# A change to a kernel

A Trainium2 kernel in raw Bass. Each change is traced through the code before it is run; then its result is given, and at the end why.

## The inputs

From the reference program:

~~~python
kernel_name = 'mk_gnn_ffn_d2_gnn_r8_1fa3ff'
~~~

The reference program's inputs, by name, type and shape:

~~~text
x: float32 [3750, 512]
src: int32 [60000]
dst: int32 [60000]
edge_type_8: int32 [60000]
edge_weight: float32 [60000]
L0_gnn_Wfc: float32 [8, 64, 512]
L0_gnn_Wa: float32 [8, 128]
L0_gnn_w1: float32 [256, 512]
L0_gnn_b1: float32 [256]
L0_gnn_w2: float32 [512, 256]
L0_gnn_b2: float32 [512]
L0_gnn_ln_g: float32 [512]
L0_gnn_ln_b: float32 [512]
L0_ffn_gate_weight: float32 [512, 16]
L0_ffn_w1: float32 [16, 512, 512]
L0_ffn_b1: float32 [16, 512]
L0_ffn_w2: float32 [16, 512, 512]
L0_ffn_b2: float32 [16, 512]
L1_gnn_W: float32 [512, 512]
L1_gnn_a_src: float32 [8, 64]
L1_gnn_a_dst: float32 [8, 64]
L1_gnn_et_emb: float32 [8, 8]
L1_gnn_ln_gamma: float32 [512]
L1_gnn_ln_beta: float32 [512]
L1_ffn_Wr: float32 [8, 512]
L1_ffn_br: float32 [8]
L1_ffn_W1: float32 [8, 512, 256]
L1_ffn_b1: float32 [8, 256]
L1_ffn_W2: float32 [8, 256, 512]
L1_ffn_b2: float32 [8, 512]
~~~

## The kernel

This version passes the check below. Parts that the changes do not touch are left out, as marked.

~~~python
from contextlib import ExitStack
import concourse.bass as bass
from concourse import mybir
F32 = mybir.dt.float32
BF16 = mybir.dt.bfloat16
I32 = mybir.dt.int32
ALU = mybir.AluOpType
ACT = mybir.ActivationFunctionType
AX = mybir.AxisListType.X
P = 128
N = 3750
D = 512
KC = D // P
NT = -(-N // P)
NPAD = NT * P
H, DH = 8, 64
E = 60000
CH = 16
GE = 256
J = GE // P
GC = 15
CL = GC * GE
EPAD = CH * CL
NG = EPAD // GE
NGR = -(-E // GE)
SB = 2 * GE
TBLK = 5
HD = D // 2
GS = GC - 2 * TBLK
SBT = 6
LEAD = 4
DR = 5
PICKS = CH * TBLK
PICKS_BEFORE = (3, 0)
TURNS_AT = ({**{22 + 3 * n: ("d", n) for n in range(GC - 1)}, 72: ("d", GC - 1), **{m: ("g", i) for i, m in enumerate((4, 9, 14, 38, 54))}},
            {**{4 + 4 * n: ("d", n) for n in range(GC - 1)}, 78: ("d", GC - 1), **{m: ("g", i) for i, m in enumerate((2, 7, 21, 37, 53))}})
OH = 4
HT = NT // 2
STEPS = NGR + NT - 1
# ... lines 40 to 48 stand in the diff
AHEAD = 3
PAD_DST = NPAD - 1
EPS = 1e-5
BIG = 1.0e30
TB = 3
NB = NT // TB
BT = TB * P
DFF0 = 256
E0 = 16
CAP = N // E0 * 2
Q0 = 4
PQ = CAP // Q0
# ... lines 61 to 63 left out
CB = 6
NEVER = 9999.0
assert TBLK * 2 + GS == GC and all(len(a) == GC + GS for a in TURNS_AT) and HT * H <= P and HT * 2 == NT
assert NT % TB == 0 and MT % TB == 0 and NT % CB == 0 and OS <= MS < HEAD and J == 2 and PQ * Q0 == CAP and NG >= NGR and P * CH * GC * J == EPAD
class Chain:
    def __init__(self, eng, sem):
        self.eng, self.sem, self.base, self.k, self.i, self.per = eng, sem, 0, 0, None, 0
# ... lines 71 to 82 left out
def wait_here(eng, sem, value, passed):
    eng.wait_ge(sem, value)
    eng.sem_inc(passed, 1)
def bcast_last(ap, n):
    return ap.unsqueeze(len(ap.shape)).to_broadcast([*ap.shape, n])
class Core:
    pass
def setup(k):
    nc = k.nc
    with ExitStack() as ctx:
        sem = lambda n: nc.alloc_semaphore(name="setup_" + n)
# ... lines 94 to 102 left out
        with nc.Block() as block:
            @block.gpsimd
            def _(pool):
                chain = Chain(pool, pool_chain)
                g = nc.gpsimd
                iota = lambda out, pattern, base=0, up=0: g.iota(out, pattern=pattern, base=base, channel_multiplier=up, allow_small_or_imprecise_dtypes=True)
                g.iota(gate_i[:, :], pattern=[[0, 1]], base=0, channel_multiplier=1)
                iota(k.steps[:, :], [[1, STEPS]])
                iota(k.node[:, :], [[P, NT]], up=1)
                iota(q7[:, :], [[0, CH], [1, H]])
                iota(spread_at[:, :], [[1, HT * H + P]], base=-HT * H)
                g.memset(one_i[:, :], 1)
                chain(g.iota(shifts[:, :], pattern=[[-1, 30]], base=29, channel_multiplier=0))
                pool.sem_inc(consts_ready, 1)
# ... lines 117 to 124 left out
            def _(dve):
# ... lines 126 to 128 left out
                v.memset(k.zero_bf[:, :], 0.0)
                dve.wait_ge(consts_ready, 1)
                v.tensor_single_scalar(pmod_i[:, 0:1], gate_i[:, :], H - 1, ALU.bitwise_and)
                chain(v.tensor_single_scalar(pmod_i[:, 1:2], gate_i[:, :], 3, ALU.logical_shift_right))
                v.tensor_copy(k.iota_bf[:, :], k.iota)
                v.tensor_copy(k.pid[:, :], gate_i[:, :])
                v.tensor_copy(k.lanes[:, 0:1], gate_i[:, :])
                v.tensor_scalar(k.lanes[:, 1:2], k.node[:, 0:1], float(P), None, ALU.add)
                v.tensor_tensor(k.bits[:, :], one_i[:, :], shifts[:, :], ALU.logical_shift_left)
                v.tensor_scalar(k.valid[:, :], k.node[:, :], float(N), None, ALU.is_lt)
                chain(v.tensor_copy(pmod[:, :], pmod_i[:, :]))
                v.tensor_scalar(k.spread[:, :], spread_at[:, :], pmod[:, 0:1], None, ALU.is_equal)
                v.tensor_copy(k.kind[:, :], pmod[:, 0:1])
                v.tensor_copy(k.half_tile[:, 0:1], pmod[:, 1:2])
                v.tensor_scalar(k.half_tile[:, 1:2], pmod[:, 1:2], float(HT), None, ALU.add)
                v.tensor_scalar(k.head_sel[:, :], k.iota[:, 0:H], pmod[:, 0:1], None, ALU.is_equal)
                v.tensor_scalar(k.head_sel_t[:, :], q7[0:H, :], k.pid[0:H, 0:1], None, ALU.is_equal)
                v.tensor_scalar(k.chunk_sel[:, 1:CH + 1], k.iota[:, 0:CH], pmod[:, 1:2], None, ALU.is_equal)
def normalise(k, out, t):
    return k.nc.vector.tensor_scalar(out, k.x[:, t, :], k.mv[:, t, 0:1], k.rstd[:, bass.ds(t, 1)], ALU.subtract, ALU.mult)
def front(k, name, layer, I, w_dram, a_src_dram, a_dst_dram):
    nc = k.nc
    slope = 0.01 if layer == 0 else 0.2
    with ExitStack() as ctx:
        sem = lambda n: nc.alloc_semaphore(name=name + n)
# ... lines 154 to 157 left out
        spread_out = k.alpha
        wide = sb("wide", [P, CL + 2], F32)
# ... lines 160 to 170 left out
        ck, cmp, freed, steps_f = (k.alpha[:, n * STEPS:(n + 1) * STEPS] for n in range(4))
        steps_i = k.alpha[:, 4 * STEPS:6 * STEPS].bitcast(I32).rearrange("p (a n) -> p a n", a=2)
        kt, kg, g256 = k.alpha[:, 6 * STEPS:6 * STEPS + NT], k.alpha[:, 6 * STEPS + NT:6 * STEPS + 2 * NT], k.alpha[:, 7 * STEPS:8 * STEPS]
# ... lines 174 to 182 left out
        hn_t = lambda c, at: (k.alpha[:, at] if c == KC - 1 else edge[:, c, at])
# ... lines 184 to 235 left out
        with nc.Block() as block:
            @block.sync
            def _(sp):
                def load_x(b):
                    rows = I["x"] if layer == 0 else k.x_rows
                    last = NT // SBT - 1
                    full = SBT - 1 if layer == 0 and b == last else SBT
                    sp.dma_start(k.x[:, b * SBT:b * SBT + full, :],
                                 rows[b * SBT * P:(b * SBT + full) * P, :].rearrange("(t p) d -> p t d", p=P)).then_inc(x_loaded[b], 16)
                    if layer == 0 and b == last:
# ... lines 246 to 262 left out
                for c in range(CH):
                    rows = slice(c * H, (c + 1) * H)
                    if layer == 0:
                        sp.dma_start(wide[rows, :].bitcast(I32), I["dst_list"][c * CL:(c + 1) * CL + 2].partition_broadcast(H)).then_inc(wide_loaded, 16)
                    else:
                        sp.dma_start(wide[rows, 0:CL], I["weight_list"][c * CL:(c + 1) * CL].partition_broadcast(H)).then_inc(wide_loaded, 16)
# ... lines 269 to 305 left out
            def _(pool):
                def pick(i):
                    for j in range(J):
                        for c in range(CH):
# ... lines 310 to 313 left out
                            pool.indirect_dma_start(picked[:, at:at + H], None, k.src_scores[:, :],
                                                    bass.IndirectOffsetOnAxis(k.src_chunks[:, n:n + 1], 0)).then_inc(gathered[i * J + j], 16)
# ... lines 316 to 328 left out
                for n in range(NT):
                    if n % 8 == 4:
                        pool.wait_ge(scattered, 16 * n)
                    pool.indirect_dma_start(k.first_scores[:, :], bass.IndirectOffsetOnAxis(k.first_edge[:, n:n + 1], 0),
# ... lines 333 to 338 left out
            def _(dve):
# ... lines 340 to 385 left out
                dst = wide[:, :].bitcast(I32)
                def make_bounds(step):
                    if step == 0:
                        dve.wait_ge(wide_loaded, 16 * CH)
                        chain(v.tensor_tensor(bounds[:, PREV, :], dst[:, 0:CL], dst[:, 1:CL + 1], ALU.is_equal))
                    elif step == 1:
                        chain(v.tensor_tensor(bounds[:, NEXT, :], dst[:, 2:CL + 2], dst[:, 1:CL + 1], ALU.is_equal))
# ... lines 393 to 398 left out
                def count_ends(t):
                    chain(v.tensor_scalar(cmp[:, 0:NGR - 1], g256[:, 0:NGR - 1], incl[:, t:t + 1], 0.0, ALU.is_lt, ALU.add, accum_out=kt[:, t:t + 1]))
                def count_steps(t):
                    v.scalar_tensor_tensor(freed[0:1, 0:NGR], k.steps[0:1, 0:NGR], kg[0:1, t:t + 1], freed[0:1, 0:NGR], ALU.is_ge, ALU.add)
                    chain(v.scalar_tensor_tensor(ck, k.steps[:, :], kt[:, t:t + 1], ck, ALU.is_gt, ALU.add))
                if layer == 0:
# ... lines 405 to 407 left out
                    v.tensor_scalar(upper, src_i, float(HT * P), None, ALU.is_ge)
                    chain(v.tensor_single_scalar(part_i[:, 1, :], src_i, 7, ALU.logical_shift_right))
                    v.scalar_tensor_tensor(split[:, 0, :], upper, float(P), part_i[:, 0, :], ALU.mult, ALU.add)
                    chain(v.scalar_tensor_tensor(split[:, 1, :], upper, -float(HT), part_i[:, 1, :], ALU.mult, ALU.add))
                    dve.sem_inc(parts_ready, 1)
                    v.tensor_single_scalar(part_i[:, 0, :], dst_i, P - 1, ALU.bitwise_and)
                    chain(v.tensor_single_scalar(part_i[:, 1, :], dst_i, 7, ALU.logical_shift_right))
                    chain(v.tensor_copy(lo_hi, part_i))
                    lanes = k.ps[7][:, 0:P]
                    chain(v.tensor_copy(lanes, k.iota))
                    for b in range(NOH):
# ... lines 419 to 421 left out
                        v.tensor_tensor(oh_lo[:, b % 2], bcast_last(lo_hi[:, 0, at], P), lanes.unsqueeze(1).to_broadcast([P, TO, P]), ALU.is_equal)
                        v.tensor_tensor(oh_hi[:, b % 2], bcast_last(lo_hi[:, 1, at], NT), lanes[:, 0:NT].unsqueeze(1).to_broadcast([P, TO, NT]),
                                        ALU.is_equal).then_inc(onehots_made, 1)
                    dve.wait_ge(onehots_used, NOH)
                    chain(v.tensor_copy(hist, k.ps[5][:, 0:NT]))
                    dve.sem_inc(hist_ready, 1)
                    v.tensor_scalar(empty, hist, 0.0, None, ALU.is_equal)
                    v.tensor_scalar(dump, k.node[:, :], float(EPAD), None, ALU.add)
# ... lines 430 to 438 left out
                    dve.sem_inc(first_ready, 1)
                else:
                    dve.wait_ge(kinds_loaded, 16 * CH + 16)
                    v.tensor_tensor(by_kind[:, :, :], et[:, :].unsqueeze(1).to_broadcast([P, CH, H]), bcast_last(k.chunk_sel[:, 1:CH + 1], H), ALU.mult)
                    chain(v.tensor_scalar(e[:, :], e[:, :].bitcast(I32), k.kind[:, 0:1], None, ALU.is_equal))
                    dve.sem_inc(kinds_ready, 1)
                    dve.wait_ge(wide_loaded, 16 * CH)
                    for m in range(MP):
                        at = piece(m)
                        dve.wait_ge(kinds_spread, m + 1)
                        v.scalar_tensor_tensor(wide[:, at], k.ps[5 + m % 2][:, 0:at.stop - at.start], 1.0, wide[:, at], ALU.add, ALU.mult).then_inc(mod_read, 1)
# ... lines 450 to 452 left out
                if layer == 0:
                    v.memset(ck, 0.0)
                    v.tensor_scalar(freed, k.steps[:, :], 3.0, None, ALU.add)
                    chain(v.tensor_scalar(g256, k.steps[:, :], float(GE), float(GE), ALU.mult, ALU.add))
                for m in range(PICKS + 1):
# ... lines 458 to 466 left out
                    if m < PICKS:
# ... lines 468 to 472 left out
                        for half in range(2):
                            ins = v.tensor_scalar(onehot[:, m % OH, half, :], row_slots[c % 2][:, 0, b * SB:(b + 1) * SB], k.lanes[:, half:half + 1], None, ALU.is_equal)
                        ins.then_inc(onehot_ready, 1)
                    if m >= 1:
                        c, b, u = (m - 1) // TBLK, (m - 1) % TBLK, (m - 1) % 2
                        if b == 0:
                            dve.wait_ge(tiles_loaded[c % 2], c // 2 * 16 + 16)
                        if m >= 3:
                            dve.wait_ge(block_done, m - 2)
                        dve.wait_ge(selected, m)
                        v.scalar_tensor_tensor(masked[0:HT * H, u, :], row_slots[c % 2][0:HT * H, 1, b * SB:(b + 1) * SB], k.half_tile[0:HT * H, 0:1],
# ... lines 484 to 497 stand in the diff
                    pe.wait_ge(hn_ready, n + 1)
                    if n >= 2:
                        pe.wait_ge(hn_t_ready, n - 1)
                    for c in range(KC):
                        mm = nc.tensor.transpose(k.ps[n % 2][:, c * P:(c + 1) * P], hn[:, n % 2, c * P:(c + 1) * P], k.ident[:, :])
                    mm.then_inc(hn_turned, 1)
                def score(g):
                    tiles = group_tiles(g)
                    pe.wait_ge(hn_t_ready, tiles[-1] + 1)
                    if g >= 2:
                        pe.wait_ge(s_taken, g - 1)
# ... lines 509 to 577 left out
                for m in range(PICKS + 1):
                    if m < PICKS:
# ... lines 580 to 582 left out
                        for part in range(3):
                            for half in range(2):
                                mm = nc.tensor.matmul(k.ps[5 + m % 2][0:HT * H, :], parts[:, part, half, :], onehot[:, m % OH, half, :],
                                                      start=(part == 0 and half == 0), stop=(part == 2 and half == 1))
# ... lines 587 to 596 left out
            def _(act):
# ... lines 598 to 604 left out
                def take_scores(g):
# ... lines 606 to 611 left out
                    nc.scalar.copy(s_t[:, g % 2, 0:w_], k.ps[2 + g % 2][0:2 * H, 0:w_]).then_inc(s_taken, 1)
                root(0)
                root(1)
                for n in range(NT):
# ... lines 616 to 620 left out
                    nc.scalar.copy(edge[:, :, at], turned_x[:, 0:KC - 1, :])
                    nc.scalar.copy(k.alpha[:, at], turned_x[:, KC - 1, :]).then_inc(hn_t_ready, 1)
# ... lines 623 to 626 left out
                for n in range(NT):
# ... lines 628 to 632 left out
                    nc.scalar.copy(z[:, n % 2, :], k.ps[3 + n % 2][:, :]).then_inc(z_copied, 1)
# ... lines 634 to 638 left out
                for m, (kind, n) in enumerate(turn_order):
# ... lines 640 to 645 left out
                    nc.scalar.copy(out, k.ps[0][:, 0:GE]).then_inc(turn_copied, 1)
                    if kind == "d" and n + DR < GC:
                        load_dst(n + DR)
                for b in range(TBLK):
                    act.wait_ge(block_done, (CH - 1) * TBLK + b + 1)
                    nc.scalar.copy(e[:, b * SB:(b + 1) * SB], sums[b])
# ... lines 652 to 654 left out
        av = k.alpha[:, :].rearrange("p (c g j h) -> p c g j h", c=CH, g=GC, j=J)
        TURNS = GC * J
        TR = PT
        with nc.Block() as block:
# ... lines 659 to 662 left out
            def _(dve):
# ... lines 664 to 696 left out
                if layer == 1:
                    chain(v.tensor_tensor(e[:, :], e[:, :], wide[:, 0:CL], ALU.mult))
# ... lines 699 to 733 left out
def aggregate(k, name, layer):
    nc = k.nc
    with ExitStack() as ctx:
        sem = lambda n: nc.alloc_semaphore(name=name + n)
        sb = lambda n, s, d: ctx.enter_context(nc.sbuf_tensor(name + n, s, d))
        zg = sb("zg", [P, SLOTS, J, D], F32)
        msg = sb("msg", [P, MS, J * 2, HW], F32)
        onehot = sb("onehot", [P, OS - 1, J, P], F32)
        spare = [a[:, :, :].rearrange("p t h -> p (t h)")[:, 0:P] for a in (k.s_src, k.s_dst)]
        lanes_of = lambda m, j: onehot[:, m, j, :] if m < OS - 1 else spare[j]
        prepared, msg_ready, summed, evicted, cleared, chain_sem = (
# ... lines 745 to 769 stand in the diff
                prepare(0)
                prepare(1)
                for n in range(STEPS):
                    evict(n)
# ... lines 774 to 780 stand in the diff
                for g in range(NGR):
                    r = g % SLOTS
                    if g >= SLOTS:
                        pool.wait_ge(slot_free, g - SLOTS + 1)
                    for j in range(J):
                        n = g * J + j
                        if n >= IN_FLIGHT:
                            f, i = divmod(n - IN_FLIGHT, J)
                            pool.wait_ge(gathered[f % SLOTS][i], (f // SLOTS + 1) * 16)
                        pool.indirect_dma_start(zg[:, r, j, :], None, k.z_rows[:, :],
                                                bass.IndirectOffsetOnAxis(k.src_groups[:, n:n + 1], 0)).then_inc(gathered[r][j], 16)
            @block.sync
            def _(sp):
                def free(n):
                    steps = sp.value_load(k.group_freed[0:1, n:n + 1], min_val=3, max_val=STEPS + 2)
                    sp.wait_ge(msg_ready, steps)
                    sp.sem_inc(slot_free, 1)
                for g in range(NGR):
                    for j in range(J):
                        sp.wait_ge(gathered[g % SLOTS][j], (g // SLOTS + 1) * 16)
                    sp.sem_inc(group_ready, 1)
                    if AHEAD <= g < AHEAD + NGR - SLOTS:
                        free(g - AHEAD)
# ... lines 804 to 824 stand in the diff
                inv = k.den_inv[:, :].rearrange("p (u h) -> p u h", h=H // 2)
                if layer == 0:
                    chain(v.tensor_scalar(inv, den, 1e-30, None, ALU.max))
                else:
                    chain(v.tensor_scalar(inv, den, 1e-10, None, ALU.add))
# ... lines 830 to 839 stand in the diff
                pe.sem_inc(summed, HEAD)
# ... lines 841 to 854 stand in the diff
    return a.rearrange("p t (a n) -> p (t a) n", a=2)
def tile_moments(k, chain, mv, stat, src):
    v = k.nc.vector
    for j in range(TB):
        ins = v.bn_stats(stat[:, j, :], src[:, j, :])
    chain(ins)
    for j in range(TB):
        ins = v.bn_aggr(mv[:, j, :], stat[:, j, :])
    return ins
def add_branch(k, dve, chain, n, res, mv, std, std_ready, gain, offset):
    v = k.nc.vector
# ... lines 866 to 885 left out
def renorm(k, act, n, xn, shift, x_ready, xn_ready):
    act.wait_ge(x_ready, n + 1)
    for j in range(TB):
        t = n * TB + j
        ins = k.nc.scalar.activation(xn[:, j, :], k.x[:, t, :], ACT.Identity, bias=shift[:, t:t + 1], scale=k.rstd[:, t:t + 1])
    ins.then_inc(xn_ready, 1)
def finish_layer0(k, I):
    nc = k.nc
    name = "fin0_"
    with ExitStack() as ctx:
        sem = lambda n: nc.alloc_semaphore(name=name + n)
# ... lines 897 to 907 left out
        room = k.alpha[:, :]
# ... lines 909 to 922 left out
        with nc.Block() as block:
# ... lines 924 to 940 left out
            def _(dve):
                v = nc.vector
                chain = Chain(dve, chain_sem)
                def divide(n):
                    a = node_sums(k, n * TB, TB).rearrange("p u (h d) -> p u h d", d=DH)
                    inv = k.den_inv[:, n * (TB * H):(n + 1) * (TB * H)].rearrange("p (u h) -> p u h", h=H // 2)
                    v.tensor_tensor(a, a, bcast_last(inv, DH), ALU.mult).then_inc(g_ready, 1)
# ... lines 948 to 953 left out
                def receive(n):
                    a = node_sums(k, n * TB, TB)
                    dve.wait_ge(y_turned, n * TB + TB)
                    chain(v.tensor_tensor(res.rearrange("p t (a n) -> p t a n", a=2), a.rearrange("p (t a) n -> p t a n", a=2),
                                          rowp[:, 0, :].rearrange("p (a n) -> p a n", a=2).unsqueeze(1).to_broadcast([P, TB, 2, HD]), ALU.add))
# ... lines 959 to 984 left out
            def _(act):
                chain = Chain(act, act_chain)
                def norm(n):
                    for j in range(TB):
                        t = n * TB + j
                        ins = nc.scalar.activation(hn[:, n % 2, j, :], k.x[:, t, :], ACT.Identity, bias=shift1[:, t:t + 1], scale=k.rstd[:, t:t + 1])
                    ins.then_inc(hn_ready, 1)
                def expo(n):
                    act.wait_ge(g_ready, n + 1)
                    chain(nc.scalar.activation(halves(ex[:, :, :]), node_sums(k, n * TB, TB), ACT.Relu, scale=-1.0))
                    nc.scalar.activation(ex[:, :, :], ex[:, :, :], ACT.Exp, scale=-1.0).then_inc(ex_ready, 1)
                def take(turned, n, out, at):
                    for j in range(TB):
                        act.wait_ge(turned, n * TB + (j + 1))
                        nc.scalar.copy(out[:, :, j * P:(j + 1) * P], k.ps[(at + j) % 2][:, :].rearrange("p (c n) -> p c n", c=KC)).then_inc(turn_copied, 1)
# ... lines 1000 to 1100 left out
def finish_layer1(k, I):
    nc = k.nc
    name = "fin1_"
    with ExitStack() as ctx:
        sem = lambda n: nc.alloc_semaphore(name=name + n)
# ... lines 1106 to 1110 left out
        x_t = k.alpha[:, 0:KC * BT].rearrange("p (c n) -> p c n", c=KC)
        zeros = k.alpha[:, KC * BT:KC * BT + D]
# ... lines 1113 to 1122 left out
        with nc.Block() as block:
# ... lines 1124 to 1139 left out
            def _(dve):
# ... lines 1141 to 1143 left out
                dve.sem_inc(shift_ready, 1)
                for n in range(NB):
                    a = node_sums(k, n * TB, TB)
                    heads = a.rearrange("p u (h d) -> p u h d", d=DH)
                    inv = k.den_inv[:, n * (TB * H):(n + 1) * (TB * H)].rearrange("p (u h) -> p u h", h=H // 2)
                    chain(v.tensor_tensor(heads, heads, bcast_last(inv, DH), ALU.mult))
# ... lines 1150 to 1162 left out
            def _(act):
                def norm(n):
                    for j in range(TB):
                        t = n * TB + j
                        ins = nc.scalar.activation(hn[:, n % 2, j, :], k.x[:, t, :], ACT.Identity, bias=shift[:, t:t + 1], scale=k.rstd[:, t:t + 1])
                    ins.then_inc(hn_ready, 1)
                def take(n):
                    if n > 0:
                        act.wait_ge(scored, n)
                    for j in range(TB):
                        act.wait_ge(x_turned, n * TB + (j + 1))
                        nc.scalar.copy(x_t[:, :, j * P:(j + 1) * P], k.ps[j][:, :].rearrange("p (c n) -> p c n", c=KC)).then_inc(turn_copied, 1)
# ... lines 1175 to 1210 left out
def choose_tokens(k, I):
    nc = k.nc
    name = "choose_"
    with ExitStack() as ctx:
        sem = lambda n: nc.alloc_semaphore(name=name + n)
# ... lines 1216 to 1238 left out
        with nc.Block() as block:
# ... lines 1240 to 1248 left out
            def _(dve):
# ... lines 1250 to 1254 left out
                v.tensor_tensor(logits[:, :, :], logits[:, :, :], bcast_last(red[:, :], E0), ALU.subtract).then_inc(to_act, 1)
# ... lines 1256 to 1262 left out
                chain(v.tensor_tensor(by_expert, logits[:, :, :], bcast_last(red[:, :], E0), ALU.mult))
                chain(v.tensor_tensor(by_expert, by_expert, bcast_last(k.valid[:, :], E0), ALU.mult))
                chain(v.tensor_tensor(by_expert, by_expert, bcast_last(vm1[:, :], E0), ALU.add))
# ... lines 1266 to 1270 left out
                with dve.Fori(0, 15) as b:
                    chain.enter(b, per)
                    bits = step_bits[:, bass.ds(b, 1), :].rearrange("p a d -> p (a d)")
                    low = step_bits[:, bass.ds(b, 1), 0:1].rearrange("p a d -> p (a d)").to_broadcast([P, E0])
                    chain(v.tensor_tensor(cand[:, :, :], thr[:, :].unsqueeze(1).to_broadcast([P, 3, E0]), bcast_last(bits, E0), ALU.bitwise_or))
                    chain(v.tensor_tensor(at_least[:, :, :, :], aff[:, :, :].unsqueeze(1).to_broadcast([P, 3, E0, NT]),
                                          bcast_last(cand[:, :, :].bitcast(F32), NT), ALU.is_ge))
                    chain(v.tensor_reduce(count[:, :, :], at_least[:, :, :, :], AX, ALU.add))
                    dve.sem_inc(to_pe, 1)
                    dve.wait_ge(from_pe, b + 1)
                    chain(v.tensor_scalar(flag[:, :, :], k.ps[0][:, 0:3 * E0].rearrange("p (d e) -> p d e", d=3), float(CAP), None, ALU.is_ge))
# ... lines 1282 to 1285 left out
                level = bcast_last(thr[:, :].bitcast(F32), NT)
                v.tensor_tensor(sel[:, 0, :, :], aff[:, :, :], level, ALU.is_gt)
                chain(v.tensor_tensor(sel[:, 1, :, :], aff[:, :, :], level, ALU.is_equal))
                dve.sem_inc(to_pe, 1)
# ... lines 1290 to 1300 left out
                chain(v.tensor_tensor(incl[:, 1], incl[:, 1], bcast_last(count[:, 0, :], NT), ALU.add))
# ... lines 1302 to 1313 left out
                chain(v.tensor_scalar(tmp_q, pos[:, :, :], float(PQ), None, ALU.is_ge))
                for q in range(2, Q0):
                    chain(v.scalar_tensor_tensor(tmp_q, pos[:, :, :], float(q * PQ), tmp_q, ALU.is_ge, ALU.add))
                v.tensor_tensor(in_quarter[:, :, :, :].rearrange("p e t q -> p (e t) q"), bcast_last(flat(tmp_q), Q0),
                                k.iota[:, 0:Q0].unsqueeze(1).to_broadcast([P, W, Q0]), ALU.is_equal)
                chain(v.scalar_tensor_tensor(place[:, :, :], tmp_q, -float(PQ), pos[:, :, :], ALU.mult, ALU.add))
                v.tensor_tensor(by_quarter[:, :, :, :, :].rearrange("p e t q f -> p (e t) q f"),
                                bcast_last(in_quarter[:, :, :, :].rearrange("p e t q -> p (e t) q"), 5),
# ... lines 1322 to 1337 left out
def experts0(k, I):
# ... lines 1339 to 1342 left out
    with ExitStack() as ctx:
        sem = lambda n: nc.alloc_semaphore(name=name + n)
# ... lines 1345 to 1357 left out
            sem(n) for n in ("chain", "turned", "xg_t_ready", "h_ready", "h_done", "y_ready", "y_done"))
# ... lines 1359 to 1365 left out
        b1_col = lambda e, f: b1[:, :, :].rearrange("p e f -> p (e f)")[:, bass.ds(e * F + f, 1)]
        gate_col = lambda e, q: k.slot_gate[:, :, :].rearrange("p e q -> p (e q)")[:, bass.ds(e * Q0 + q, 1)]
        tokens = k.slot_token[:, :, :].rearrange("p e q -> p (e q)")
        gates = k.slot_gate[:, :, :].rearrange("p e q -> p (e q)")
        with nc.Block() as block:
# ... lines 1371 to 1381 left out
            def _(pool):
                def gather(n, u):
                    wait_here(pool, gather_tok_ready, n + 1, passed)
                    for q in range(Q0):
                        pool.indirect_dma_start(xg[:, u, q, :], None, k.hn_rows[:, :],
                                                bass.IndirectOffsetOnAxis(gather_tok[:, u, q:q + 1], 0)).then_inc(gathered[u], 16)
                def body(i, last):
                    for u in range(U):
                        if not last:
# ... lines 1391 to 1393 left out
                        for q in range(Q0):
                            pool.indirect_dma_start(k.x_rows[:, :], bass.IndirectOffsetOnAxis(add_tok[:, u, q:q + 1], 0),
                                                    y[:, u, q, :], None, compute_op=ALU.add).then_inc(added, 16)
                        pool.wait_ge(added, i * (U * Q0 * 16) + (u + 1) * Q0 * 16)
                        pool.sem_inc(added_all, 1)
# ... lines 1399 to 1404 left out
            def _(dve):
                v = nc.vector
                chain = Chain(dve, chain_sem)
                def place_list(n, b):
                    at = k.place[:, :, :].rearrange("p e t -> p (e t)")[:, bass.ds(n * NT, NT)]
                    v.tensor_tensor(placed[:, b], bcast_last(at, PQ), k.iota_bf[:, 0:PQ].unsqueeze(1).to_broadcast([P, NT, PQ]),
                                    ALU.is_equal).then_inc(placed_ready, 1)
                def read_list(n, b):
                    dve.wait_ge(list_copied, n + 1)
                    at = bass.ds(n * Q0, Q0)
                    v.tensor_tensor(part[:, 1, :], listed[:, b, :, 4], listed[:, b, :, 3], ALU.add)
                    chain(v.scalar_tensor_tensor(part[:, 0, :], listed[:, b, :, 1], float(P), listed[:, b, :, 0], ALU.mult, ALU.add))
                    v.tensor_tensor(gates[:, at], part[:, 1, :], listed[:, b, :, 2], ALU.add)
                    chain(v.tensor_copy(tokens[:, at], part[:, 0, :]))
                def body(i, lists, last):
                    for u in range(U):
# ... lines 1421 to 1425 left out
                        v.tensor_copy(add_tok[:, u, :], tokens[:, bass.ds(e * Q0, Q0)]).then_inc(add_tok_ready, 1)
                        dve.wait_ge(w_loaded[u], i * 48 + 48)
                        for q in range(Q0):
                            dve.wait_ge(y_ready, i * (U * Q0) + (u * Q0 + q + 1))
                            if q == 0 and not last:
                                v.tensor_copy(gather_tok[:, u, :], tokens[:, bass.ds(e * Q0 + U * Q0, Q0)]).then_inc(gather_tok_ready, 1)
# ... lines 1432 to 1435 left out
                dve.sem_inc(added_all, U)
                dve.sem_inc(y_done, U * Q0)
# ... lines 1438 to 1453 left out
            def _(act):
                def take(n):
                    for q in range(Q0):
                        act.wait_ge(turned, n * Q0 + (q + 1))
                        nc.scalar.copy(xg_t[:, :, q * PQ:(q + 1) * PQ],
                                       k.ps[q][:, 0:KC * PQ].rearrange("p (c n) -> p c n", c=KC)).then_inc(xg_t_ready, 1)
                def take_list(n, bank, b):
                    act.wait_ge(list_summed, n + 1)
                    nc.scalar.copy(listed[:, b, :, :].rearrange("p q f -> p (q f)"), k.ps[bank][0:PQ, 0:Q0 * 5]).then_inc(list_copied, 1)
                def body(i, lists, last):
                    for u in range(U):
# ... lines 1465 to 1467 left out
                        if not (last and u == U - 1):
# ... lines 1469 to 1480 left out
            def _(pe):
# ... lines 1482 to 1491 left out
                def sum_list(n, bank, b):
                    pe.wait_ge(placed_ready, n + 1)
                    for t in range(NT):
                        mm = nc.tensor.matmul(k.ps[bank][0:PQ, 0:Q0 * 5], placed[:, b, t, :],
                                              k.by_quarter[:, bass.ds(n, 1), t, :, :].rearrange("p a q f -> p (a q f)"),
                                              start=(t == 0), stop=(t == NT - 1))
                    mm.then_inc(list_summed, 1)
                def body(i, lists, last):
                    for u in range(U):
                        pe.wait_ge(w_loaded[u], i * 48 + 48)
                        pe.wait_ge(xg_t_ready, i * (U * Q0) + (u * Q0 + Q0))
                        if not last:
# ... lines 1504 to 1508 left out
                        if not (last and u == U - 1):
# ... lines 1510 to 1537 left out
def route1(k, I):
    nc = k.nc
    name = "route1_"
    with ExitStack() as ctx:
        sem = lambda n: nc.alloc_semaphore(name=name + n)
# ... lines 1543 to 1576 left out
        with nc.Block() as block:
# ... lines 1578 to 1586 left out
            def _(pool):
                g = nc.gpsimd
                g.iota(tile_at[:, :], pattern=[[P, MT]], base=0, channel_multiplier=0, allow_small_or_imprecise_dtypes=True)
                g.iota(dump[:, :], pattern=[[P, 2]], base=MT * P, channel_multiplier=1, allow_small_or_imprecise_dtypes=True).then_inc(consts, 1)
            @block.vector
            def _(dve):
# ... lines 1593 to 1600 left out
                v.tensor_tensor(lg[:, :, :], lg[:, :, :], bcast_last(red[:, :], E1), ALU.subtract).then_inc(to_act, 1)
# ... lines 1602 to 1604 left out
                chain(v.tensor_tensor(lg[:, :, :], lg[:, :, :], bcast_last(red[:, :], E1), ALU.mult))
# ... lines 1606 to 1616 left out
                v.tensor_tensor(k.weights[:, :, :], top[:, :, 0:2], bcast_last(red[:, :], 2), ALU.mult)
                expert = k.iota[:, 0:E1].unsqueeze(1).to_broadcast([P, NT, E1])
                for s in range(2):
                    ins = v.tensor_tensor(oh[:, s, :, :], expert, bcast_last(top_f[:, s, :], E1), ALU.is_equal)
                chain(ins)
                for s in range(2):
                    ins = v.tensor_tensor(oh[:, s, :, :], oh[:, s, :, :], bcast_last(k.valid[:, :], E1), ALU.mult)
# ... lines 1624 to 1629 left out
                chain(v.tensor_scalar(n_f[:, :], incl[:, :, NT - 1], float(P - 1), None, ALU.add))
                chain(v.tensor_copy(n_i[:, :], n_f[:, :]))
                chain(v.tensor_single_scalar(n_i[:, :], n_i[:, :], 7, ALU.logical_shift_right))
# ... lines 1633 to 1638 left out
                chain(v.tensor_tensor(slot_e[:, :, :].rearrange("p t e -> p e t"), incl[:, :, :], bcast_last(n_f[:, :], NT), ALU.add))
# ... lines 1640 to 1650 left out
                chain(v.tensor_single_scalar(slot_i[:, 1, :], slot_i[:, 1, :], 7, ALU.logical_shift_right))
                chain(v.tensor_copy(slot_bf[:, :, :], slot_i[:, :, :]))
                chain(v.tensor_tensor(high, bcast_last(slot_bf[:, 1, :], MT), k.iota_bf[:, 0:MT].unsqueeze(1).to_broadcast([P, W2, MT]), ALU.is_equal))
# ... lines 1654 to 1657 left out
                dve.sem_inc(named_ready, 1)
                for b in range(PIECES):
# ... lines 1660 to 1662 left out
                    v.tensor_tensor(low[:, b % LOWS, :, :], bcast_last(slot_bf[:, 0, at], P), k.iota_bf[:, :].unsqueeze(1).to_broadcast([P, WB, P]),
                                    ALU.is_equal).then_inc(low_ready, 1)
# ... lines 1665 to 1670 left out
                chain(v.scalar_tensor_tensor(lane_f[:, :], k.ps[2][:, MT:2 * MT], float(P), lane_f[:, :], ALU.mult, ALU.add))
# ... lines 1672 to 1689 left out
def experts1(k, I):
    nc = k.nc
    name = "exp1_"
    with ExitStack() as ctx:
        sem = lambda n: nc.alloc_semaphore(name=name + n)
# ... lines 1695 to 1705 left out
        R = MT // TB
        with nc.Block() as block:
            @block.sync
            def _(sp):
                rows = k.slot_out[0:MT * P].rearrange("(t p) d -> t p d", p=P)
                sp.sem_inc(y_free, TB)
                with sp.Fori(0, R) as i:
# ... lines 1713 to 1716 left out
                    sp.sem_inc(y_free, TB)
            @block.gpsimd
            def _(pool):
                for n in range(MT):
                    if n >= TB:
                        pool.wait_ge(turned, n + 1)
                    pool.indirect_dma_start(xin[:, n % TB, :], None, k.hn_rows[:, :],
                                            bass.IndirectOffsetOnAxis(k.slot_tokens[:, n:n + 1], 0)).then_inc(x_loaded[n % TB], 16)
            @block.vector
            def _(dve):
# ... lines 1727 to 1732 left out
                def body(i, last):
                    expert = [dve.value_load(k.tile_expert[0:1, bass.ds(i * TB + j, 1)], min_val=0, max_val=E1 - 1) for j in range(TB)]
# ... lines 1735 to 1760 left out
            def _(pe):
# ... lines 1762 to 1790 left out
                pe.sem_inc(y_done, TB)
                pe.sem_inc(x_t_ready, TB)
                pe.sem_inc(g_ready, TB)
                pe.sem_inc(turned, TB)
# ... lines 1795 to 1807 left out
def combine1(k, out):
    nc = k.nc
    name = "combine_"
    with ExitStack() as ctx:
        sem = lambda n: nc.alloc_semaphore(name=name + n)
# ... lines 1813 to 1816 left out
        chain_sem = sem("chain")
        gathered = [sem(f"gathered{j}") for j in range(CB)]
        R = NT // CB
        with nc.Block() as block:
# ... lines 1821 to 1836 left out
            def _(pool):
                with pool.Fori(0, R) as i:
                    for j in range(CB):
                        wait_here(pool, idx_ready, i * CB + (j + 1), passed)
                        for s in range(2):
                            pool.indirect_dma_start(yg[:, j, s, :], None, k.slot_out[:, :],
                                                    bass.IndirectOffsetOnAxis(idx[:, j, s:s + 1], 0)).then_inc(gathered[j], 16)
            @block.sync
            def _(sp):
                with sp.Fori(0, R - 1) as i:
                    sp.wait_ge(x_done, i * CB + CB)
                    sp.dma_start(out[0:(R - 1) * CB * P, :].rearrange("(i j p) d -> i p j d", j=CB, p=P)[i],
                                 k.x[:, bass.ds(i * CB, CB), :]).then_inc(stored, 16)
                sp.wait_ge(x_done, NT)
                last = (R - 1) * CB
                sp.dma_start(out[last * P:(NT - 1) * P, :].rearrange("(j p) d -> p j d", p=P), k.x[:, last:NT - 1, :]).then_inc(stored, 16)
                sp.dma_start(out[(NT - 1) * P:N, :], k.x[0:N - (NT - 1) * P, NT - 1, :]).then_inc(stored, 16)
                sp.wait_ge(stored, 16 * (R + 1))
def build(nc, I, out):
    k = Core()
    k.nc = nc
    with ExitStack() as ctx:
        sb = lambda n, s, d: ctx.enter_context(nc.sbuf_tensor(n, s, d))
        k.banks = ctx.enter_context(nc.psum_tensor("bank", [P, 8, 512], F32))
        k.ps = [k.banks[:, b, :] for b in range(8)]
# ... lines 1862 to 1874 left out
        k.before = sb("before", [P, P], F32)
        k.steps = sb("steps", [P, STEPS], F32)
        k.iota = k.steps[:, 0:P]
# ... lines 1878 to 1882 left out
        k.lanes = sb("lanes", [P, 2], F32)
# ... lines 1884 to 1892 left out
        k.step_group = sb("step_group", [1, STEPS + 2], I32)
        k.step_tile = sb("step_tile", [1, LATE + STEPS], I32)
        k.group_freed = sb("group_freed", [1, NGR], I32)
        k.zero_bf = sb("zero_bf", [P, P], BF16)
        k.step_base = sb("step_base", [P, STEPS], F32)
# ... lines 1898 to 1914 left out
        for layer in range(2):
            w, a_src, a_dst = (("L0_gnn_WfcT", "L0_gnn_a_src", "L0_gnn_a_dst"), ("L1_gnn_WT", "L1_gnn_a_src", "L1_gnn_a_dst"))[layer]
            with ExitStack() as gnn:
                k.alpha = gnn.enter_context(nc.sbuf_tensor(f"alpha{layer}", [P, NG * J * H], F32))
                stage(front, f"front{layer}_", layer, I, I[w], I[a_src], I[a_dst])
                k.acc_all = gnn.enter_context(nc.sbuf_tensor(f"acc{layer}", [P, (NT + 1) * 2, HW], F32))
# ... lines 1921 to 1959 left out
    I = {n: nc.dram_tensor("in_" + n, v.shape, mb.dt.from_np(v.dtype), kind="ExternalInput").ap() for n, v in arrays.items()}
# ... lines 1961 to 1964 left out
~~~

## The check

Each version is built for the chip and then run in the instruction-level simulator with its race detector on. The run must end, and the outputs must be finite and agree with the reference within bounds. A version can fail by a data race, a semaphore race, a deadlock, NaN or inf, wrong values, a read of memory that it has not written, or a refusal by the build. The simulator fills memory that was never written with NaN and refuses most reads of bytes that still belong to an earlier tile.

## Change 1, to the kernel above

~~~diff
--- before.py
+++ after.py
@@ -40,9 +40,10 @@
 HEAD = 6
 MS = 4
 OS = 3
-COEF = 3
+SCALE_BLOCK = 16
+SCALE_RING = 64
 SLOTS = 8
-IN_FLIGHT = 2
+IN_FLIGHT = 3
 LATE = 1
 HD = D // 2
 HW = HD + H // 2
@@ -484,14 +485,22 @@
                                                k.ps[5 + u][0:HT * H, :], ALU.is_equal, ALU.mult).then_inc(mask_done, 1)
                 if layer == 0:
                     v.tensor_copy(steps_i[:, 1, :], ck)
-                    v.tensor_scalar(k.step_base[:, :], ck, float(P), None, ALU.mult)
+                    chain(v.tensor_scalar(k.step_base[:, :], ck, float(P), None, ALU.mult))
+                    tile, third, last = steps_i[0:1, 1, :], steps_i[0:1, 0, :], steps_f[0:1, :]
+                    packed = k.step_tile[:, LATE:]
+                    v.tensor_scalar(packed, tile, 512.0, 272.0, ALU.mult, ALU.add)
+                    chain(v.tensor_scalar(third, tile, 43.0, None, ALU.mult))
+                    chain(v.tensor_single_scalar(third, third, 7, ALU.logical_shift_right))
+                    chain(v.scalar_tensor_tensor(third, third, -3.0, tile, ALU.mult, ALU.add))
+                    v.tensor_scalar(last, third, 2.0, None, ALU.is_equal)
+                    chain(v.scalar_tensor_tensor(packed, third, -238.0, packed, ALU.mult, ALU.add))
+                    chain(v.scalar_tensor_tensor(packed, last, 336.0, packed, ALU.mult, ALU.add))
                     chain(v.tensor_tensor(steps_f, k.steps[:, :], ck, ALU.subtract))
                     chain(v.tensor_copy(steps_i[:, 0, :], steps_f))
-                    v.memset(k.step_tile[:, 0:LATE], 0)
+                    v.memset(k.step_tile[:, 0:LATE], 272)
                     v.memset(k.step_group[:, STEPS:], 0)
                     v.tensor_copy(k.group_freed[:, :], freed[0:1, 0:NGR])
-                    v.tensor_copy(k.step_group[:, 0:STEPS], steps_i[0:1, 0, :])
-                    chain(v.tensor_copy(k.step_tile[:, LATE:], steps_i[0:1, 1, :]))
+                    chain(v.tensor_copy(k.step_group[:, 0:STEPS], steps_i[0:1, 0, :]))
             @block.tensor
             def _(pe):
                 def turn(n):
@@ -745,25 +754,23 @@
             sem("prepared"), sem("msg_ready"), sem("summed"), sem("evicted"), sem("cleared"), sem("chain"))
         group_ready, slot_free = sem("group_ready"), sem("slot_free")
         gathered = [[sem(f"gathered{r}_{j}") for j in range(J)] for r in range(SLOTS)]
-        lanes = k.ps[4][:, 0:P]
-        scale = [k.ps[5 + u][:, 0:J * H] for u in range(COEF)]
+        lanes = k.iota[:, :]
+        scales = k.banks[:, 6:8, :].rearrange("p b n -> p (b n)")
+        scales_ready = sem("scales_ready")
         zslots = zg[:, :, :, :].rearrange("p r j d -> p r (j d)")
         with nc.Block() as block:
             @block.scalar
             def _(act):
                 def evict(n):
                     act.wait_ge(evicted, n + 1)
-                    t = act.value_load(k.step_tile[0:1, bass.ds(n, 1)], min_val=0, max_val=NT - 1)
+                    x = act.value_load(k.step_tile[0:1, n:n + 1], min_val=0, max_val=(NT - 1) * 512 + 272)
                     act.wait_ge(summed, n + (HEAD - 1))
-                    nc.scalar.copy(k.acc_all[:, bass.ds(t * 2, 2), :], k.banks[:, bass.ds(((t + 1) & 1) * 2, 2), 0:HW]).then_inc(evicted, 1)
+                    nc.scalar.copy(k.acc_all[:, bass.ds((x >> 9) * 2, 2), :], k.banks[:, bass.ds((x >> 6) & 6, 2), 0:HW]).then_inc(evicted, 1)
                 def prepare(n):
-                    if n >= COEF:
-                        act.wait_ge(msg_ready, n)
                     g = act.value_load(k.step_group[0:1, bass.ds(n, 1)], min_val=0, max_val=NGR - 1)
                     act.wait_ge(summed, n + (HEAD - MS + 1))
                     coef = k.alpha[:, bass.ds(g * (J * H), J * H)]
-                    nc.scalar.copy(msg[:, n % MS, :, HD:HW], coef.rearrange("p (u h) -> p u h", u=J * 2))
-                    nc.scalar.copy(scale[n % COEF], coef).then_inc(prepared, 1)
+                    nc.scalar.copy(msg[:, n % MS, :, HD:HW], coef.rearrange("p (u h) -> p u h", u=J * 2)).then_inc(prepared, 1)
                 act.sem_inc(evicted, 1)
                 act.sem_inc(msg_ready, 2)
                 act.wait_ge(cleared, 1)
@@ -774,7 +781,7 @@
                     prepare(n + 2)
                 evict(STEPS)
                 act.wait_ge(summed, STEPS + HEAD)
-                nc.scalar.copy(k.acc_all[:, NT * 2:, :], k.banks[:, (NT - 1) % 2 * 2:(NT - 1) % 2 * 2 + 2, 0:HW]).then_inc(evicted, 1)
+                nc.scalar.copy(k.acc_all[:, NT * 2:, :], k.banks[:, (NT - 1) % 3 * 2:(NT - 1) % 3 * 2 + 2, 0:HW]).then_inc(evicted, 1)
                 act.wait_ge(evicted, STEPS + 3)
             @block.gpsimd
             def _(pool):
@@ -804,21 +811,27 @@
             @block.vector
             def _(dve):
                 v = nc.vector
-                v.memset(k.banks[:, 0:4, :], 0.0)
-                v.tensor_copy(lanes, k.iota[:, :]).then_inc(cleared, 1)
-                dve.wait_ge(cleared, 1)
+                v.memset(k.banks[:, 0:6, :], 0.0).then_inc(cleared, 1)
+                def load_scales(b):
+                    g, wide = b * SCALE_BLOCK, min(SCALE_BLOCK, NGR - b * SCALE_BLOCK) * J * H
+                    at = g % SCALE_RING * J * H
+                    return v.tensor_copy(scales[:, at:at + wide], k.alpha[:, g * J * H:g * J * H + wide]).then_inc(scales_ready, 1)
+                load_scales(0)
                 for n in range(STEPS):
                     m = n % MS
+                    if n % SCALE_BLOCK == 0 and n < NGR:
+                        dve.wait_ge(scales_ready, n // SCALE_BLOCK + 1)
+                    if n % SCALE_BLOCK == SCALE_BLOCK // 2 and n + SCALE_BLOCK // 2 < NGR:
+                        load_scales(n // SCALE_BLOCK + 1)
                     g = dve.value_load(k.step_group[0:1, n:n + 1], min_val=0, max_val=NGR - 1)
                     dve.wait_ge(summed, n + 1 + HEAD - OS)
                     for j in range(J):
                         v.tensor_scalar(lanes_of(n % OS, j), lanes, k.step_base[:, n:n + 1],
                                         k.dst_groups[:, bass.ds(g * J + j, 1)], ALU.add, ALU.is_equal)
-                    dve.wait_ge(prepared, n + 1)
                     dve.wait_ge(group_ready, g + 1)
                     z = zslots[:, bass.ds(g & (SLOTS - 1), 1), :].rearrange("p a (u h d) -> p (a u) h d", h=H // 2, d=DH)
                     v.tensor_tensor(msg[:, m, :, 0:HD].rearrange("p u (h d) -> p u h d", d=DH), z,
-                                    bcast_last(scale[n % COEF].rearrange("p (u h) -> p u h", u=J * 2), DH), ALU.mult).then_inc(msg_ready, 1)
+                                    bcast_last(scales[:, bass.ds((g & (SCALE_RING - 1)) * (J * H), J * H)].rearrange("p (u h) -> p u h", u=J * 2), DH), ALU.mult).then_inc(msg_ready, 1)
                 chain = Chain(dve, chain_sem)
                 dve.wait_ge(evicted, STEPS + 3)
                 den = k.acc_all[:, 2:, HD:HW]
@@ -830,10 +843,10 @@
                 chain(v.reciprocal(k.den_inv[:, :], k.den_inv[:, :]))
             @block.tensor
             def _(pe):
-                bank = lambda t, half: bass.ds((t & 1) * 2 + half, 1)
-                def open_tile(t):
+                bank = lambda b, half: bass.ds(b + half, 1)
+                def open_tile(b):
                     for half in range(2):
-                        mm = nc.tensor.matmul(k.banks[:, bank(t, half), 510:512].rearrange("p a n -> p (a n)"), k.zero_bf[:, :], k.zero_bf[:, 0:2],
+                        mm = nc.tensor.matmul(k.banks[:, bank(b, half), 510:512].rearrange("p a n -> p (a n)"), k.zero_bf[:, :], k.zero_bf[:, 0:2],
                                               start=True, stop=True, skip_group_check=True)
                     return mm
                 pe.wait_ge(cleared, 1)
@@ -841,14 +854,15 @@
                 open_tile(0)
                 for n in range(STEPS):
                     m = n % MS
-                    t = pe.value_load(k.step_tile[0:1, n + LATE:n + LATE + 1], min_val=0, max_val=NT - 1)
+                    x = pe.value_load(k.step_tile[0:1, n + LATE:n + LATE + 1], min_val=0, max_val=(NT - 1) * 512 + 272)
                     pe.wait_ge(msg_ready, n + 3)
+                    pe.wait_ge(prepared, n + 1)
                     for j in range(J):
                         for half in range(2):
-                            nc.tensor.matmul(k.banks[:, bank(t, half), 0:HW].rearrange("p a n -> p (a n)"), lanes_of(n % OS, j), msg[:, m, j * 2 + half, :],
+                            nc.tensor.matmul(k.banks[:, bank(x & 6, half), 0:HW].rearrange("p a n -> p (a n)"), lanes_of(n % OS, j), msg[:, m, j * 2 + half, :],
                                              start=False, stop=True, skip_group_check=True)
-                    pe.wait_ge(evicted, n + 3)
-                    open_tile(t + 1).then_inc(summed, 1)
+                    pe.wait_ge(evicted, n + 2)
+                    open_tile((x >> 3) & 6).then_inc(summed, 1)
 def node_sums(k, t, n):
     return k.acc_all[:, t * 2 + 2:(t + n) * 2 + 2, 0:HD]
 def halves(a):
~~~

### Trace

1. Hunks in order.
   - Constants: COEF goes; SCALE_BLOCK=16 and SCALE_RING=64 arrive; IN_FLIGHT goes from 2 to 3.
   - Front, layer 0: `step_tile` now holds a packed int, built in `steps_i` row 0, `steps_f` and `k.step_tile`; its LATE entry becomes 272.
   - Aggregate setup: `lanes` moves to `k.iota` in SBUF, `scales` takes PSUM banks 6-7, and semaphore `scales_ready` is new.
   - ACT: `evict` decodes x; `prepare` loses its `msg_ready` wait and its scale copy; the final copy uses `% 3`.
   - DVE: memset covers banks 0-5, `load_scales` is new, and the waits on `cleared` and `prepared` go.
   - PE: banks come from x, a `prepared` wait is added, and the `evicted` wait drops from n+3 to n+2.

2. Packing. x = 512·t + 272 − 238·third + 336·last.
   - t%3=0, low part 272: `x & 6`=0, `(x >> 3) & 6`=34&6=2, `(x >> 6) & 6`=4.
   - t%3=1, low part 34: 2, then 4, then 0.
   - t%3=2, low part 272−476+336=132: 4, then 16&6=0, then 2.
   - These are the current, next and previous bank pairs. The low part stays below 512, so `x >> 9` is t.
   - Is 43·t>>7 equal to t//3 up to NT−1=29? t=2: 86→0; t=3: 129→1; t=26: 1118→8; t=29: 1247→9. Yes. The largest x is at most 15120, within `max_val`, and every number is exact in fp32.

3. Order inside the packing. `tile` is written by the unchained `tensor_copy`, followed by a chained op on the same FIFO engine. `third` is chained at each step. `last` is written unchained, but the chained packed update follows it before `last` is read. `steps_f` and `steps_i[:, 0, :]` are rewritten only after that chain. The last chained op also follows the 272 memset. This closes, with the Chain body left out.

4. IN_FLIGHT=3. At pool n=3, divmod(0,2) waits `gathered[0][0]` ≥ 16. Each slot and half has its own semaphore, and reuse eight groups later waits on `slot_free`. Closed.

5. Three bank pairs. After evict(i), `evicted` is i+2. `summed` starts at 6 and is n+7 after step n. Evict(n) waits `summed` ≥ n+5, so steps up to n−2 are complete. It reads tile(n−1)−1, whose last step is at most n−2.
   - Can PE's open at step n hit a bank still being read? It opens t+1, the pair of t−2. Readers of t−2 are evict(k) with tile(k−1)=t−1, so k ≤ n. `pe.wait_ge(evicted, n + 2)` means evict(n) is done.
   - Can the matmuls of step n collide with evict(n)? It reads tile(n−1)−1 while PE writes tile(n−1) or the next, 1 or 2 apart modulo 3. Evict(n+1) reads t−1 while the open touches t+1, 2 apart. Evict(n+2) needs step n complete. No collision.
   - First trip: evict(0) reads 272, so banks 4-5, zeroed by the memset and ordered by `cleared`. Last: 29%3=2 gives banks 4-5 for the final copy, after `summed` ≥ STEPS+6. `evicted` ends at 1+(STEPS+1)+1=STEPS+3. Closed.

6. Scales. NGR=235, J·H=16, so a block is 256 columns and the ring is 1024, two banks exactly.
   - Loads: block 0 up front, then at n=8, 24, ..., 216 for blocks 1 to 14; block 14 is 11·16=176 columns. Waits at n=0, 16, ..., 224 ask for 1 to 15, and there are 15 loads.
   - Is the group loaded? g ≤ n, so its block is at most n//16, already waited for.
   - Is a live group overwritten? A load at step n replaces groups up to n+23−64=n−41. With STEPS=NGR+NT−1, g lags n by at most 29. Closed.
   - The multiply has z in SBUF and one PSUM operand, which the Trainium skill's PSUM page allows (at most one for VectorE). Banks 6-7 are touched by DVE alone here.

7. Message slots without DVE's `prepared` wait. DVE writes columns 0:HD, ACT writes HD:HW. DVE's reuse waits `summed` ≥ n+4, steps up to n−3 complete, enough for four message slots and three one-hot slots. PE reads both halves after `msg_ready` ≥ n+3 and `prepared` ≥ n+1. The data is ordered.

8. Deadlock? ACT runs prepare(0), prepare(1), evict(0), prepare(2), and so on. PE step n needs prepare(n), which precedes evict(n−1), and evict(n), which needs only steps up to n−2. prepare(n+2) needs `summed` ≥ n+5, also steps up to n−2. No cycle.

9. What else did the removed `dve.wait_ge(prepared, n + 1)` order? `msg_ready` has two incrementers: `act.sem_inc(msg_ready, 2)` at the head of ACT's stream, and DVE's `.then_inc(msg_ready, 1)` per step. Formerly DVE's first increment followed `prepared` ≥ 1, which ACT raised after its +2. So 3 could only mean 2+1.
   - Does any remaining wait on DVE step 0 lead back to ACT? `scales_ready` is DVE's own. `summed` ≥ 4 is met by PE's `pe.sem_inc(summed, HEAD)`, and PE depends only on DVE's `cleared` there. `group_ready` ≥ 1 comes from SP after the pool gathers; the first eight groups need no `slot_free`. None passes through ACT.
   - How far can DVE go without ACT? `summed`=6 admits steps with n+4 ≤ 6, so n=0, 1, 2. That is three increments: `msg_ready`=3 with ACT's +2 still absent.
   - Which waits see it? PE at n=0: `pe.wait_ge(msg_ready, n + 3)`, that is ≥ 3, can be met by ACT 2 + DVE 1 or by DVE 3. SP's `free` at g=3 waits `msg_ready` ≥ steps with minimum 3, and at 3 it has the same two ways.
   - Does the later `pe.wait_ge(prepared, n + 1)` cure it? It comes after the ambiguous wait on PE, and it orders neither SP's wait nor DVE's first three increments against ACT's +2. From DVE step 3 on, `summed` ≥ 7 needs PE step 0, hence `prepared` and ACT; the exposure is confined to the start.
   - Does it harm data? DVE alone at 3 has done more steps than needed, so values stay right. The fault is in the semaphore ordering only.

10. Remaining operands. `lanes` from `k.iota` is SBUF fp32, written in setup. Slices `bass.ds(x & 6 ...)` reach at most bank 8, and `(x >> 9) * 2` at most 58+2 of 62. How the builder lowers `>>` is not shown.

11. Weighing. Packing, bank rotation, scale ring and data ordering all close. One thing does not: ACT's +2 on `msg_ready` has lost its order against DVE's increments, so the first PE wait and SP's first `msg_ready` wait can be met by different increments. That is independent of computed values and lies at the start of aggregate, before any output. The forecast is a semaphore race; the uncertainty is whether the detector reports this unordered credit when ACT in practice posts it early.

Verdict before the run: it fails with a semaphore race (chance of passing: 25 in 100).

### Result

The version failed with a semaphore race.

~~~text
SemaphoreRace: DVE (I-22684) increments semaphore 101:aggregate0_msg_ready from 4 to 5 and is not ordered after PE (I-34758)'s wait for it >= 3, which can be met by Activation (I-4243) (incremented it to 2) and also by this update: on hardware the wait may pass after either.
~~~

## Trying a fix

Step 9 found this fault. PE's `msg_ready` wait for 3 can count ACT's 2 or DVE's third increment, which here moved the count from 4 to 5. A repair must order the credit before every DVE increment; issuing it from DVE does so for PE and SP alike.

~~~diff
--- before.py
+++ after.py
@@ -773,5 +773,4 @@
                     nc.scalar.copy(msg[:, n % MS, :, HD:HW], coef.rearrange("p (u h) -> p u h", u=J * 2)).then_inc(prepared, 1)
                 act.sem_inc(evicted, 1)
-                act.sem_inc(msg_ready, 2)
                 act.wait_ge(cleared, 1)
                 prepare(0)
@@ -812,4 +811,5 @@
             def _(dve):
                 v = nc.vector
+                dve.sem_inc(msg_ready, 2)
                 v.memset(k.banks[:, 0:6, :], 0.0).then_inc(cleared, 1)
                 def load_scales(b):
~~~

DVE becomes the only incrementer of `msg_ready`, and the credit precedes its step increments. A value of 3 can then only mean 2 plus step 0, and the increments of steps 1 and 2 follow those that PE counted. All thresholds and totals stay as they are. ACT no longer waits on this semaphore, so no new cycle arises. The remaining risk is a second fault that this early stop hid, in the bank rotation or the scale ring, although their counts close. Chance of passing: 88 in 100.

The patched version passed the check.

The pass confirms that the patched version clears the check, scale ring and bank rotation included; it was not run on a chip. The patch cures the ambiguity: DVE makes every `msg_ready` increment, credit first, and the thresholds stay. It adds no wait and gives up no part of the change. The try's phrase "before every DVE increment" asked for more than the rule does: DVE's first increment is among those that a wait for 3 or more counts on either path, so an order of ACT's credit before the second would also do. A single `dve.wait_ge(prepared, 1)` before DVE's loop would be another place to mend, at the price of holding DVE's first step for ACT; it was not run.

## Why change 1 failed

The rule comes from the message and from how the check treats a wait for at least a count: an increment that the wait did not count must not be able to meet it in place of one that it counted; an order after the wait or after the increments that it counted rules that out. Before the change, `dve.wait_ge(prepared, n + 1)` gave that order.

On a chip the wait would pass no earlier than after DVE's step 0 on either path, and PE's `prepared` wait guards ACT's half, so the printed code points to an objection by the checker only; not run.

The trace in hindsight. The forecast was right, by the right cause. Step 9 decided it: it followed DVE's remaining waits and counted how far DVE gets without ACT. Its remark that values stay right agrees with the code.

Steps 2, 5 and 6 hold on a recount: low parts 272, 34 and 132, `evicted` ending at STEPS+3, fifteen scale blocks.

Step 3 rested on the left-out Chain body, and step 10 left the lowering of `>>` open; the pass of the patched version settles these for the check. Step 11's doubt whether the detector reports an early credit is settled: it does.

To carry over. When a wait is moved to another engine, check every semaphore whose increments it ordered: if two engines increment one semaphore, an increment that a wait did not count must not be able to meet that wait in place of one that it counted; an order after that wait or after the increments that it counted rules that out. Issuing the initial credit from the engine that makes the other increments is one way to get that order.
